# A change to a kernel

A Trainium2 kernel in raw Bass. Each change is traced through the code before it is run; then its result is given, and at the end why.

## The inputs

From the reference program:

~~~python
kernel_name = 'mk_cond_seq_d2_seqx_r8_b1f871'
~~~

The reference program's inputs, by name, type and shape:

~~~text
x: float32 [2, 512, 128]
cond_1024: float32 [2, 128]
L0_cond_norm1_w: float32 [128]
L0_cond_film1_w: float32 [128, 256]
L0_cond_film1_b: float32 [256]
L0_cond_q_w: float32 [128, 128]
L0_cond_q_b: float32 [128]
L0_cond_k_w: float32 [128, 128]
L0_cond_k_b: float32 [128]
L0_cond_v_w: float32 [128, 128]
L0_cond_v_b: float32 [128]
L0_cond_proj_w: float32 [128, 128]
L0_cond_proj_b: float32 [128]
L0_cond_norm2_w: float32 [128]
L0_cond_film2_w: float32 [128, 256]
L0_cond_film2_b: float32 [256]
L0_cond_mlp_w1: float32 [128, 512]
L0_cond_mlp_b1: float32 [512]
L0_cond_mlp_w2: float32 [512, 128]
L0_cond_mlp_b2: float32 [128]
L1_cond_W_ada: float32 [128, 128]
L1_cond_b_ada: float32 [128]
L1_cond_ln1_g: float32 [128]
L1_cond_ln1_b: float32 [128]
L1_cond_Wqkv: float32 [3072, 128]
L1_cond_qn_g: float32 [64]
L1_cond_qn_b: float32 [64]
L1_cond_kn_g: float32 [64]
L1_cond_kn_b: float32 [64]
L1_cond_Wout: float32 [128, 1024]
L1_cond_mlp_g: float32 [128]
L1_cond_mlp_b: float32 [128]
L1_cond_Wgate: float32 [8, 128]
L1_cond_fc1s: float32 [8, 512, 128]
L1_cond_b1s: float32 [8, 512]
L1_cond_fc2s: float32 [8, 128, 512]
L1_cond_b2s: float32 [8, 128]
~~~

## The kernel

This version passes the check below. Parts that the changes do not touch are left out, as marked.

~~~python
from contextlib import ExitStack
import concourse.bass as bass
from concourse import mybir
P = 128
F32 = mybir.dt.float32
F32R = mybir.dt.float32r
BF16 = mybir.dt.bfloat16
I32 = mybir.dt.int32
ALU = mybir.AluOpType
ACT = mybir.ActivationFunctionType
AX = mybir.AxisListType.X
BYTES = {F32: 4, F32R: 4, BF16: 2, I32: 4}
# ... lines 13 to 25 left out
def film_attention_then_expert_choice(
# ... lines 27 to 30 left out
    B, N, D = x.shape
    TOK = B * N
    TC = TOK // P
    NC = N // P
    HD = qn_g.shape[0]
    H = Wqkv.shape[0] // 3 // HD
    WC = Wqkv.shape[0] // P
    KC = H * HD // P
    HID = mlp_w1.shape[1]
    HC = HID // P
    E, DD, _ = fc1s.shape
# ... lines 42 to 45 left out
    PAIRS = 3
    RUN = 2 * PAIRS * B
    assert UNITS % RUN == 2 * PER
    EPS0, EPS1 = 1e-6, 1e-5
# ... lines 50 to 56 left out
    with ctx:
# ... lines 58 to 67 left out
        def sem(name):
            return ctx.enter_context(nc.semaphore(name))
        pair0 = ctx.enter_context(nc.psum_tensor("pair0", [P, 2, 512], F32))
        bank = [pair0[:, 0, :], pair0[:, 1, :]]
# ... lines 72 to 77 left out
        ident = keep("ident", [P, P])
# ... lines 79 to 94 left out
        wgate_T = keep("wgate_T", [P, E])
# ... lines 96 to 108 left out
        xn = early("xn", [P, TC, D])
# ... lines 110 to 115 left out
        x_mid = early("x_mid", [P, TC, D])
# ... lines 117 to 130 left out
        wgate = early("wgate", [E, D])
# ... lines 132 to 135 left out
        wqkv_raw = early("wqkv_raw", [P, WC, D])
# ... lines 137 to 153 left out
        v_s = loop("v_s", [P, 2 * PAIRS, NC, D + 1])
        kq32 = loop("kq32", [P, 2, N // 2])
        q_s = loop("q_s", [P, PAIRS, 2, N], F32R)
        k_s = loop("k_s", [P, PAIRS, 2, N], F32R)
        k_low = loop("k_low", [P, PAIRS, 2, N], F32R)
        q_shift = loop("q_shift", [P, PAIRS, 2, N], F32R)
# ... lines 160 to 197 left out
        w_rows = Area(area_start + 20 * E * D)("w_rows", [E, 2, N])
        w_slot = moe("w_slot", [P, E])
        early_in, late_in, film1_in, film2_in, wada_in, x_loaded, qkv_in, bcast_in, mlp_in, wqkv_in, wout_in, fc_in = (
            sem(n) for n in ("early_in", "late_in", "film1_in", "film2_in", "wada_in", "x_loaded", "qkv_in", "bcast_in", "mlp_in",
                             "wqkv_in", "wout_in", "fc_in"))
        proj_in = sem("proj_in")
        consts = sem("consts")
        act_step, dve_step, pool_step = sem("act_step"), sem("dve_step"), sem("pool_step")
        cols_T, cols_ready, cond_exp, silu_ready, film1_done, ada_done, affine_ready = (
            sem(n) for n in ("cols_T", "cols_ready", "cond_exp", "silu_ready", "film1_done",
                             "ada_done", "affine_ready"))
        norm_in, norm_sq, norm_ss, norm_rstd, norm_done, norm_T, h_act, h_dve, h_split = (
            sem(n) for n in ("norm_in", "norm_sq", "norm_ss", "norm_rstd", "norm_done", "norm_T",
                             "h_act", "h_dve", "h_split"))
        xpb_ready, xmb_ready = sem("xpb_ready"), sem("xmb_ready")
        qkv0_done, q0_ready, k0_ready, v0_ready = (
            sem(n) for n in ("qkv0_done", "q0_ready", "k0_ready", "v0_ready"))
        s0_done, max0_done, exp0_done, p0_ready, pT0_done, pT0_copied, o0_done, o0_copied, proj0_done, mid_ready = (
            sem(n) for n in ("s0_done", "max0_done", "exp0_done", "p0_ready", "pT0_done", "pT0_copied",
                             "o0_done", "o0_copied", "proj0_done", "mid_ready"))
        u0_done, gelu0_done, y0_done = sem("u0_done"), sem("gelu0_done"), sem("y0_done")
        wT_done, wT_copied, w_split = (sem(n) for n in ("wT_done", "wT_copied", "w_split"))
        centring_ready, centre_ready = sem("centring_ready"), sem("centre_ready")
        qkv_done, sq_done, qk_taken, mean_ready, rstd_done, normed, v_placed = (
            sem(n) for n in ("qkv_done", "sq_done", "qk_taken", "mean_ready", "rstd_done", "normed", "v_placed"))
        kqT_done, kq_affine, highs_done, lows_done, q_hi_moved, split_done, o_normed = (
            sem(n) for n in ("kqT_done", "kq_affine", "highs_done", "lows_done", "q_hi_moved", "split_done",
                             "o_normed"))
        o_rec_done = sem("o_rec_done")
        sq_summed = sem("sq_summed")
# ... lines 228 to 234 stand in the diff
        tn_means, tn_ss, tn_scale, tn_done, tn_high, tn_diff, tn_split = (
            sem(n) for n in ("tn_means", "tn_ss", "tn_scale", "tn_done", "tn_high", "tn_diff", "tn_split"))
        digit_step, cmp_done, count_done = sem("digit_step"), sem("cmp_done"), sem("count_done")
        masks_ready, ranks_done, taken_ready, slots_done, slots_ready, hots_done, gate_split = (
            sem(n) for n in ("masks_ready", "ranks_done", "taken_ready", "slots_done", "slots_ready",
                             "hots_done", "gate_split"))
        fcT_done, fcT_copied = sem("fcT_done"), sem("fcT_copied")
        xg_done, xg_ready, wslot_done, wslot_ready, hotT_done, hotT_copied = (
            sem(n) for n in ("xg_done", "xg_ready", "wslot_done", "wslot_ready", "hotT_done",
                             "hotT_copied"))
        w_rows_done, w_rows_copied = sem("w_rows_done"), sem("w_rows_copied")
        sum_copied, sumT_done = sem("sum_copied"), sem("sumT_done")
        fc1_done, gelu_done, fc2_done, y_ready, sum_done, final_ready, stored = (
            sem(n) for n in ("fc1_done", "gelu_done", "fc2_done", "y_ready", "sum_done", "final_ready",
                             "stored"))
        def banks_of(p):
            return {1: pair0, 3: pair4}.get(p, pair) if isinstance(p, int) else pair
        def in_banks(p):
            return banks_of(p)[:, :, :].rearrange("p a (c w) -> p (a c) w", c=2)
        def piece_at(t, p_in, lo=0, hi=P):
            half = p_in % 2 * (N // 2)
            return t[lo:hi, p_in // 2 % PAIRS, :, half:half + N // 2]
        def kq_from(p):
            return kq_second[:, :, :] if isinstance(p, int) and p in (1, 3) else kq32[:, :, :]
        def turn_bank(p):
            return bank[3] if isinstance(p, int) and p < 2 else bank[1]
        def pair_free(p, p_in):
            return 4 * (p - 4) if p_in % 2 == 0 else 4 * (p - 5)
        def due(u, lo, hi):
            return not isinstance(u, int) or lo <= u <= hi
# ... lines 265 to 274 left out
        QK_BANKS, WOUT_BANKS, V_BANKS = 2 * KC // 4, KC // 4, H // 4
        W_BANKS = QK_BANKS + WOUT_BANKS + V_BANKS
        SPLITS = QK_BANKS + V_BANKS
        def weight_bank(n):
            return bank[7] if n < QK_BANKS + WOUT_BANKS else bank[5 + n % 2]
        def weight_part(t, n):
            if n < QK_BANKS:
                kind, h0 = (1, 0)[n * 4 // KC], n * 8 % H
                return t[:, h0:h0 + 8, kind * HD:kind * HD + HD]
            m = n - QK_BANKS - WOUT_BANKS
            h0 = m // 2 * 8
            return t[:, h0:h0 + 8, 2 * HD:2 * HD + D].rearrange("p (k t) d -> p t k d", t=2)[:, m % 2, :, :]
        def weight_psum(n):
            return weight_bank(n)[:, :].rearrange("p (h d) -> p h d", d=HD if n < QK_BANKS else D)
# ... lines 289 to 306 left out
        def _(sp):
            for dst, src in early_loads:
                sp.dma_start(dst, src).then_inc(early_in, 16)
            sp.dma_start(film1[:, :], film1_w).then_inc(film1_in, 16)
            for t, src in ((wq0, q_w), (wk0, k_w), (wv0, v_w)):
                sp.dma_start(t[:, :], src).then_inc(qkv_in, 16)
# ... lines 313 to 318 stand in the diff
            sp.dma_start(film2[:, :], film2_w).then_inc(film2_in, 16)
            sp.dma_start(wp0[:, :], proj_w).then_inc(proj_in, 16)
            sp.dma_start(w10[:, :], mlp_w1).then_inc(mlp_in, 16)
# ... lines 322 to 327 stand in the diff
            sp.dma_start(fc1_raw[:, :, :, :], fc1s.rearrange("e (c p) d -> p e c d", p=P)).then_inc(fc_in, 16)
            sp.dma_start(fc2_raw[:, :, :], fc2s.rearrange("e d h -> d e h")).then_inc(fc_in, 16)
            sp.dma_start(b2_all[:, :, :], b2s.unsqueeze(0).to_broadcast([P, E, D])).then_inc(fc_in, 16)
            for half in range(2):
                sp.wait_ge(final_ready, half + 1)
                sp.dma_start(out[half].rearrange("(c p) d -> p c d", p=P),
                             final[:, half * NC:half * NC + NC, :]).then_inc(stored, 16)
            sp.wait_ge(stored, 32)
        @block.gpsimd
        def _(pool):
            steps = [0]
            def link(ins):
                steps[0] += 1
                ins.then_inc(pool_step, 1)
                pool.wait_ge(pool_step, steps[0])
            link(pool.memset(ident[:, :], 0.0))
            pool.affine_select(out=ident[:, :], in_=ident[:, :], compare_op=ALU.not_equal, fill=1.0, base=0,
                               pattern=[[-1, P]], channel_multiplier=1).then_inc(consts, 1)
            pool.memset(minus_half[:, :], -0.5).then_inc(consts, 1)
            link(pool.memset(head_eps[:, :], HD * EPS1))
            link(pool.memset(ones_bf[:, :], 1.0))
# ... lines 349 to 353 left out
            link(pool.memset(centring[:, :], 0.0))
            link(pool.memset(centring[0:HD, 0:HD], -1.0 / HD))
            link(pool.memset(centring[HD:P, HD:P], -1.0 / HD))
            pool.tensor_tensor(centring[:, :], centring[:, :], ident[:, :], ALU.add).then_inc(centring_ready, 1)
            pool.wait_ge(centring_ready, 1)
            link(pool.tensor_scalar(minus_ident[:, :], ident[:, :], -1.0, None, ALU.mult))
            link(pool.memset(own_chunk[:, :, :], 0.0))
            link(pool.affine_select(out=own_chunk[:, :, :], in_=own_chunk[:, :, :], compare_op=ALU.not_equal, fill=1.0,
                                    base=0, pattern=[[-1, NC], [0, P]], channel_multiplier=1))
            def norm_scale(k, b, eps):
                pool.wait_ge(norm_ss, 2 * k + b + 1)
                at = slice(b * NC, b * NC + NC)
                link(pool.tensor_scalar(meansq[:, at], sumsq[:, at], 1.0 / D, eps, ALU.mult, ALU.add))
                pool.tensor_tensor(rstd[:, at], meansq[:, at], minus_half[:, at], ALU.pow).then_inc(norm_rstd, 1)
            norm_scale(0, 0, EPS0)
            norm_scale(0, 1, EPS0)
            pool.wait_ge(x_loaded, 16)
            pool.wait_ge(bcast_in, 48)
            pool.wait_ge(norm_done, 2)
# ... lines 373 to 385 stand in the diff
                                   mb0[:, :].unsqueeze(1).to_broadcast([P, NC, D]), ALU.add).then_inc(xmb_ready, 1)
            norm_scale(2, 0, EPS1)
            def piece_scale(p, p_in, lows_before):
                wait(pool, sq_summed, p + 1)
                wait(pool, lows_done, 2 * lows_before)
                wait(pool, rstd_done, p)
# ... lines 392 to 396 left out
                pool.tensor_tensor(qk_rstd[:, p_in % 2, :, :].rearrange("p c t -> p (c t)"),
                                   qk_ms[:, :, :].rearrange("p c t -> p (c t)"),
                                   minus_half[:, 0:2 * NC], ALU.pow).then_inc(rstd_done, 1)
            def piece_low(p, p_in, scales_before):
                wait(pool, highs_done, p + 1)
                wait(pool, rstd_done, scales_before)
                wait(pool, st_done, pair_free(p, p_in))
                for lo, dst in ((HD, q_s), (0, k_low)):
                    hi = lo + HD
                    pool.tensor_tensor(piece_at(dst, p_in, lo, hi), kq32[lo:hi, :, :],
                                       piece_at(k_s, p_in, lo, hi).bitcast(F32), ALU.subtract)\
                        .then_inc(lows_done, 1)
            def piece_norm(p, p_in):
                wait(pool, rstd_done, p + 1)
# ... lines 411 to 416 left out
            def time(u, r, head):
                if due(u, 0, UNITS - 3):
                    piece_norm(u + 2, r + 2)
                if due(u, 0, UNITS - 3):
# ... lines 421 to 441 stand in the diff
            link(pool.tensor_tensor(rstd[:, :], meansq[:, :], minus_half[:, :], ALU.pow))
            pool.tensor_tensor(shift[:, :], centre[:, :], rstd[:, :], ALU.mult).then_inc(tn_scale, 1)
# ... lines 444 to 450 stand in the diff
                   .then_inc(norm_sq, 1)
            square(x_in, 0)
            square(x_in, 1)
            act.wait_ge(cols_ready, 1)
            act.activation(silu[:, 0, :], cols[:, 0:B], ACT.Exp, scale=-1.0).then_inc(cond_exp, 1)
            def into_h(k):
# ... lines 457 to 459 left out
                act.activation(h_T[:, 0:N], bank[1][:, :], ACT.Identity, bias=affine[:, k, 1, 0:1],
                               scale=affine[:, k, 0, 0:1]).then_inc(h_act, 1)
            into_h(0)
            for b in range(B):
                act.wait_ge(qkv0_done, 3 * b + 2)
                act.activation(kT0[:, b * N:b * N + N], bank[5 + b][:, :], ACT.Identity, bias=col("k_b"))\
                   .then_inc(k0_ready, 1)
            def turned0(g):
                act.wait_ge(pT0_done, g + 1)
                wait(act, o0_done, g - 1)
                act.activation(pT0[:, g % 2, :, :].rearrange("p c n -> p (c n)"), bank[3 + g % 2][:, :],
                               ACT.Copy).then_inc(pT0_copied, 1)
            def copy_weights(n):
                act.wait_ge(wT_done, n + 1)
                if n < QK_BANKS or n >= QK_BANKS + WOUT_BANKS:
                    act.activation(weight_part(w_hi, n), weight_psum(n), ACT.Copy).then_inc(wT_copied, 1)
                else:
                    m = n - QK_BANKS
                    act.activation(wout_T[:, 4 * m:4 * m + 4, :].rearrange("p c d -> p (c d)"),
                                   weight_bank(n)[:, :], ACT.Copy).then_inc(wT_copied, 1)
            for g in range(TC):
# ... lines 481 to 486 left out
                if 1 <= g <= QK_BANKS + WOUT_BANKS:
                    copy_weights(g - 1)
            turned0(TC - 2)
            act.wait_ge(mid_ready, 1)
            square(x_mid, 0)
            turned0(TC - 1)
            act.wait_ge(exp0_done, TC)
            act.activation(table_call[:, 0:1], minus_half[:, 0:1], ACT.Gelu)
            copy_weights(QK_BANKS + WOUT_BANKS)
# ... lines 496 to 502 stand in the diff
                act.activation(u0[:, c, b * N:b * N + N], bank[3 + n % 2][:, :], ACT.Gelu,
# ... lines 504 to 517 stand in the diff
                               bank[1][:, half * (N // 2):(half + 1) * (N // 2)], ACT.Identity,
                               bias=affine[:, 2, 1, 0:1], scale=affine[:, 2, 0, 0:1]).then_inc(h_act, 1)
            act.activation(table_call[:, 0:1], minus_half[:, 0:1], ACT.Exp)
            def piece_square(p):
# ... lines 522 to 525 left out
            def piece_copy(p, p_in):
                wait(act, normed, p - 1)
                act.activation(qk_raw[:, p_in % 2, :, :], in_banks(p)[:, :, 0:2 * HD], ACT.Copy)\
                   .then_inc(qk_taken, 1)
            def piece_v(p, p_in):
                wait(act, pv_done, pair_free(p, p_in))
                heads, chunks = p_in // 2 % PAIRS * 2, p_in % 2 * 2
                act.activation(v_s[:, heads:heads + 2, chunks:chunks + 2, 0:D],
                               in_banks(p)[:, :, 2 * HD:2 * HD + D].rearrange("p (c h) d -> p h c d", h=2), ACT.Copy)\
                   .then_inc(v_placed, 1)
            def piece_affine(p):
# ... lines 537 to 542 stand in the diff
                wait(act, highs_done, p + 1)
                act.activation(piece_at(q_s, p_in, 0, HD), piece_at(k_s, p_in, HD, P).bitcast(F32), ACT.Copy)\
                   .then_inc(q_hi_moved, 1)
            def q_high_beside(p, p_in):
                wait(act, q_hi_moved, p + 1)
                wait(act, st_done, pair_free(p, p_in))
# ... lines 549 to 556 stand in the diff
                act.activation(piece_at(k_s, p_in, HD, P), piece_at(k_s, p_in, 0, HD).bitcast(F32), ACT.Copy)\
                   .then_inc(split_done, 1)
            def keys_exp(u, k):
                wait(act, st_done, 4 * u + k + 1)
                wait(act, pv_done, 4 * u + k - 1)
                act.activation(probs_T[:, k % 2, :], bank[2 + k % 2][:, :], ACT.Exp).then_inc(exp_done, 1)
            def time(u, r, head):
# ... lines 564 to 567 left out
                if isinstance(u, int) and u == 2:
# ... lines 569 to 579 left out
                    q_high(u + 2, r + 2)
                if back:
                    keys_exp(u - 1, 3)
                if turning:
# ... lines 584 to 599 stand in the diff
            act.wait_ge(norm_T, 6)
            for half in range(2):
                at = half * (N // 2)
                act.activation(h_T[:, N + at:N + at + N // 2], bank[2][:, at:at + N // 2], ACT.Identity,
# ... lines 604 to 624 left out
            for b in range(B):
# ... lines 626 to 629 left out
                if b == 0:
                    act.wait_ge(xaT_done, 1)
                    act.activation(xa_T[:, 0:N], bank[6], ACT.Copy).then_inc(xaT_act, 1)
# ... lines 633 to 639 left out
            def copy_experts(n):
                act.wait_ge(fcT_done, n + 1)
                dst = fc1_T[:, n, :] if n < E else fc2_T[:, n - E, :, :].rearrange("p c d -> p (c d)")
                act.activation(dst, bank[1 + n % 4][:, :], ACT.Copy).then_inc(fcT_copied, 1)
# ... lines 644 to 649 left out
            for half in range(2):
                at = slice(half * NC, half * NC + NC)
                act.wait_ge(tn_done, NC * (half + 1))
                act.activation(tn_hi[:, at, :], tn[:, at, :], ACT.Copy).then_inc(tn_high, 1)
# ... lines 654 to 683 left out
            act.activation(sum_T[:, 0:N], bank[7], ACT.Copy).then_inc(sum_copied, 1)
        @block.vector
        def _(dve):
            steps = [0]
            def link(ins):
                steps[0] += 1
                ins.then_inc(dve_step, 1)
                dve.wait_ge(dve_step, steps[0])
# ... lines 692 to 695 left out
            def scaled(k, b, src):
                dve.wait_ge(norm_rstd, 2 * k + b + 1)
                at = slice(b * NC, b * NC + NC)
                dve.tensor_tensor(xn[:, at, :], src[:, at, :], spread(rstd[:, at], [P, NC, D]), ALU.mult)\
                   .then_inc(norm_done, 1)
            def into_h(k):
                dve.wait_ge(norm_T, 2 * k + 2)
                dve.tensor_scalar(h_T[:, N:TOK], bank[2][:, :], affine[:, k, 0, 1:2], affine[:, k, 1, 1:2],
# ... lines 704 to 709 left out
            link(dve.tensor_scalar(silu[:, 0, :], silu[:, 0, :], 1.0, None, ALU.add))
            link(dve.reciprocal(silu[:, 1, :], silu[:, 0, :]))
            dve.tensor_tensor(silu[:, 2, :], silu[:, 1, :], cols[:, 0:B], ALU.mult).then_inc(silu_ready, 1)
            scaled(0, 0, x_in)
            def film_affine(k, film, fb, w):
                link(dve.tensor_scalar(affine[:, k, 0, :], film[:, 0:B], col(fb), 1.0, ALU.add, ALU.add))
                dve.tensor_scalar(affine[:, k, 0, :], affine[:, k, 0, :], col(w), None, ALU.mult)
                link(dve.tensor_scalar(affine[:, k, 1, :], film[:, B:2 * B], col(fb, 1), None, ALU.add))
# ... lines 718 to 720 left out
            scaled(0, 1, x_in)
            def late_cols():
                dve.wait_ge(cols_T, 2)
                link(dve.tensor_copy(cols[:, EARLY:NROWS], bank[0][:, 0:NROWS - EARLY]))
# ... lines 725 to 728 left out
            def late_affine():
# ... lines 730 to 733 left out
                link(dve.tensor_scalar(affine[:, 2, 1, :], bank[0][:, 8:8 + B], col("b_ada"), col("ln1_b"),
# ... lines 735 to 738 left out
            for b in range(B):
                dve.wait_ge(qkv0_done, 3 * b + 1)
                dve.tensor_scalar(qT0[:, b * N:b * N + N], bank[3 + b][:, :], col("q_b"), float(D) ** -0.5,
                                  ALU.add, ALU.mult).then_inc(q0_ready, 1)
                dve.wait_ge(qkv0_done, 3 * b + 3)
                dve.tensor_tensor(v0[:, b * NC:b * NC + NC, :],
                                  bank[(7, 0)[b]][:, :].rearrange("p (c d) -> p c d", d=D),
                                  vb0[:, :].unsqueeze(1).to_broadcast([P, NC, D]), ALU.add).then_inc(v0_ready, 1)
            def attended0(b):
                dve.wait_ge(o0_done, NC * (b + 1))
                dve.tensor_copy(oT0[:, b * N:b * N + N], bank[5 + b][:, :]).then_inc(o0_copied, 1)
            def batch_out0(b):
                dve.wait_ge(proj0_done, b + 1)
                dve.wait_ge(xpb_ready, 1)
                dve.tensor_tensor(x_mid[:, b * NC:b * NC + NC, :], x_in[:, b * NC:b * NC + NC, :],
                                  bank[(7, 0)[b]][:, :].rearrange("p (c d) -> p c d", d=D), ALU.add)\
                   .then_inc(mid_ready, 1)
            def weights_low(n):
                dve.wait_ge(wT_copied, n + 1)
                dve.tensor_tensor(weight_part(w_lo, n), weight_psum(n), weight_part(w_hi, n).bitcast(F32),
                                  ALU.subtract).then_inc(w_split, 1)
            for g in range(TC + 1):
                if g < TC:
# ... lines 762 to 775 stand in the diff
                    late_affine()
                if g == NC + 2:
                    attended0(0)
# ... lines 779 to 794 stand in the diff
                dve.wait_ge(xmb_ready, b + 1)
                link(dve.tensor_tensor(x_att[:, at, :], x_mid[:, at, :],
                                       bank[(7, 4)[b]][:, :].rearrange("p (c d) -> p c d", d=D), ALU.add))
                link(dve.tensor_reduce(centre[:, at], x_att[:, at, :], AX, ALU.add, negate=True))
            def split_h(lo, hi):
                at = slice(lo, hi)
                link(dve.tensor_copy(h_hi[:, at], h_T[:, at]))
                dve.tensor_tensor(h_lo[:, at], h_T[:, at], h_hi[:, at].bitcast(F32), ALU.subtract)\
                   .then_inc(h_split, 1)
            at = slice(0, NC)
            block_out(0)
# ... lines 806 to 812 stand in the diff
                split_h(half * (N // 2), (half + 1) * (N // 2))
            def piece_ss(p):
                wait(dve, sq_done, p + 1)
                wait(dve, mean_ready, p)
                dve.tensor_reduce(qk_ss[:, :, :], qk_sq[:, :, :, :], AX, ALU.add).then_inc(sq_summed, 1)
            def piece_norm(p, p_in):
                wait(dve, rstd_done, p + 1)
# ... lines 820 to 824 left out
            def piece_high(p, p_in):
                wait(dve, kq_affine, p + 1)
                wait(dve, st_done, pair_free(p, p_in))
                dve.tensor_copy(piece_at(k_s, p_in), kq_from(p)).then_inc(highs_done, 1)
            def low_here(p, lo, dst):
                wait(dve, highs_done, p + 1)
                return dve.tensor_tensor(piece_at(dst, p, lo, lo + HD), kq_from(p)[lo:lo + HD, :, :],
                                         piece_at(k_s, p, lo, lo + HD).bitcast(F32), ALU.subtract)
            def row_max(u, c):
                wait(dve, s_done, 4 * u + c + 1)
                if c == 0:
                    wait(dve, shift_done, u)
                dve.tensor_reduce(negmax[:, c:c + 1], bank[0][:, :], AX, ALU.max, negate=True).then_inc(max_done, 1)
# ... lines 838 to 844 stand in the diff
            def unit_out(u, r, half):
                if half == 0:
                    sums = pair4[:, :, 0:2 * (D + 1)].rearrange("p b (t w) -> p b t w", w=D + 1)[:, :, :, D:D + 1]
# ... lines 848 to 877 left out
            piece_ss(1)
            piece_norm(0, 0)
            block_out(1)
# ... lines 881 to 893 stand in the diff
            row_max(0, 1)
            dve.wait_ge(h_act, 6)
            split_h(N + N // 2, TOK)
# ... lines 897 to 909 left out
            low_here(3, HD, q_s).then_inc(q_low_done, 1)
# ... lines 911 to 920 left out
            dve.tensor_copy(xa_T[:, N:TOK], bank[6]).then_inc(xaT_dve, 1)
            logits = bank[7][:, 0:TC * E].rearrange("p (c e) -> p c e", e=E)
            dve.wait_ge(logits_done, 1)
            link(dve.tensor_reduce(gate_m[:, 0, :], logits, AX, ALU.max))
            dve.tensor_tensor(gate_x[:, :, :], logits, spread(gate_m[:, 0, :], [P, TC, E]), ALU.subtract)\
               .then_inc(logits_sub, 1)
            dve.wait_ge(gate_exp, 1)
            link(dve.tensor_reduce(gate_m[:, 0, :], gate_x[:, :, :], AX, ALU.add))
            link(dve.reciprocal(gate_m[:, 1, :], gate_m[:, 0, :]))
            link(dve.tensor_tensor(gate[:, :, :], gate_x[:, :, :], spread(gate_m[:, 1, :], [P, TC, E]), ALU.mult))
            over = lambda t: t.unsqueeze(1).to_broadcast([P, TC, E])
            counts = bank[0][:, 0:CANDS * E].rearrange("p (c e) -> p c e", e=E)
            INITS, OPS = 1 + 2 * CANDS, 7
            def settle(n, slot):
                done = INITS + OPS * n
                dve.wait_ge(digit_step, done - 1)
                for half in range(2):
                    at = slice(half * NC, half * NC + NC)
                    dve.tensor_tensor(at_least[:, at, :, :],
                                      gate[:, at, :].unsqueeze(2).to_broadcast([P, NC, CANDS, E]),
                                      cand[:, :, :].bitcast(F32).unsqueeze(1).to_broadcast([P, NC, CANDS, E]),
# ... lines 942 to 947 left out
                dve.tensor_tensor(next_base[:, :, :], next_offset[:, :, :],
                                  thr[:, :].unsqueeze(1).to_broadcast([P, CANDS, E]), ALU.bitwise_or)\
# ... lines 950 to 971 left out
            link(dve.tensor_copy(gate_r[:, :, :, 0], gate[:, :, :]))
            dve.tensor_tensor(gate_r[:, :, :, 1], gate[:, :, :], gate_r[:, :, :, 0].bitcast(F32), ALU.subtract)\
               .then_inc(gate_split, 1)
            dve.wait_ge(ranks_done, 1)
            link(dve.tensor_scalar(need[:, :], bank[0][:, 0:E], -1.0, float(CAP), ALU.mult, ALU.add))
            ranks = bank[0][:, 64:64 + TC * E].rearrange("p (c e) -> p c e", e=E)
            link(dve.tensor_tensor(rank[:, :, :], ranks, over(need[:, :]), ALU.is_lt))
            link(dve.tensor_tensor(rank[:, :, :], rank[:, :, :], ties[:, :, :], ALU.mult))
# ... lines 980 to 983 left out
            link(dve.scalar_tensor_tensor(out=slot_of[:, :, :].rearrange("p c e -> p (c e)"),
# ... lines 985 to 989 left out
            for c in range(TC):
                dve.tensor_tensor(onehot[:, c, :, :], iota_row[:, :].unsqueeze(1).to_broadcast([P, E, CAP]),
                                  spread(slot_of[:, c, :], [P, E, CAP]), ALU.is_equal).then_inc(hots_done, 1)
            def copy_weights(q):
                dve.wait_ge(w_rows_done, q + 1)
                dve.tensor_copy(w_rows[:, q, :], bank[7 - q][0:E, :]).then_inc(w_rows_copied, 1)
# ... lines 996 to 1002 left out
            copy_weights(0)
            for e in range(E):
# ... lines 1005 to 1007 left out
                link(dve.tensor_tensor(y_sum[:, e % 2, :], b2_all[:, e, :], bank[3 + e % 2][:, 0:D], ALU.add))
                link(dve.tensor_scalar(y_hi[:, e, :], y_sum[:, e % 2, :], w_slot[:, e:e + 1], None, ALU.mult))
                dve.scalar_tensor_tensor(out=y_lo[:, e, :], in0=y_sum[:, e % 2, :], scalar=w_slot[:, e:e + 1],
                                         in1=y_hi[:, e, :].bitcast(F32), op0=ALU.mult, op1=ALU.subtract)\
                   .then_inc(y_ready, 1)
                if e == 1:
                    copy_weights(1)
            dve.wait_ge(sum_done, 2)
            dve.wait_ge(sum_copied, 1)
            dve.tensor_copy(sum_T[:, N:TOK], bank[5][:, :]).then_inc(sum_copied, 1)
# ... lines 1018 to 1021 left out
                   .then_inc(final_ready, 1)
        @block.tensor
        def _(pe):
            def turn4(dst, srcs):
# ... lines 1026 to 1034 stand in the diff
                for part in range(2):
                    last = pe.matmul(dst[:, B * part:B * part + B], w[:, part * D:part * D + D],
# ... lines 1037 to 1042 stand in the diff
                pe.wait_ge(v0_ready, 2)
                pe.transpose(bank[0][:, 0:NROWS - EARLY], late_rows[:, :],
                             ident[0:NROWS - EARLY, 0:NROWS - EARLY])
                pe.transpose(bank[0][:, P:2 * P], wada[:, :], ident[:, :]).then_inc(cols_T, 1)
# ... lines 1047 to 1053 left out
            def turn_norm(k, b):
                pe.wait_ge(norm_done, 2 * k + b + 1)
                turn4(bank[1 + b], [xn[:, b * NC + c, :] for c in range(NC)])\
                    .then_inc(norm_T, 1)
            turn_norm(0, 0)
            turn_norm(0, 1)
# ... lines 1060 to 1062 left out
            for b in range(B):
                hb = h_T[:, b * N:b * N + N]
# ... lines 1065 to 1073 left out
            def scores0(g):
# ... lines 1075 to 1078 left out
                pe.matmul(bank[1 + g % 2][:, :], qT0[:, g * P:g * P + P], kT0[:, b * N:b * N + N],
                          start=True, stop=True).then_inc(s0_done, 1)
            def turn0(g):
# ... lines 1082 to 1085 left out
                turn4(bank[3 + g % 2], [p0[:, g % 2, c * P:c * P + P] for c in range(NC)]).then_inc(pT0_done, 1)
# ... lines 1087 to 1103 left out
            def make_weights(n):
                dst = weight_bank(n)
                if n == 0:
                    pe.wait_ge(wqkv_in, 16)
                    pe.wait_ge(v0_ready, 1)
                    pe.wait_ge(centring_ready, 1)
                elif n <= QK_BANKS + WOUT_BANKS:
                    pe.wait_ge(wT_copied, n)
                    pe.wait_ge(w_split, min(n, QK_BANKS))
                if n < QK_BANKS:
                    for c in range(4):
                        last = pe.matmul(dst[:, c * P:c * P + P], wqkv_raw[:, 4 * n + c, :], centring[:, :],
                                         start=True, stop=True)
                elif n < QK_BANKS + WOUT_BANKS:
                    if n == QK_BANKS:
                        pe.wait_ge(wout_in, 32)
                    at = (n - QK_BANKS) * 4
                    last = turn4(dst, [wout[:, (at + c) * P:(at + c + 1) * P] for c in range(4)])
                else:
                    m = n - QK_BANKS - WOUT_BANKS
                    if m < 2:
                        pe.wait_ge(o0_copied, m + 1)
                    else:
                        pe.wait_ge(w_split, QK_BANKS + m - 1)
                    for k in range(4):
                        h = m // 2 * 8 + 2 * k + m % 2
                        part = slice(h % 2 * HD, h % 2 * HD + HD)
                        last = pe.matmul(dst[:, k * D:k * D + D], wqkv_raw[part, 2 * KC + h // 2, :],
                                         wout_T[part, h // 2, :], start=True, stop=True)
                last.then_inc(wT_done, 1)
            for g in range(TC + 3):
# ... lines 1135 to 1143 left out
                    late_products()
                if 1 <= g <= QK_BANKS + WOUT_BANKS:
                    make_weights(g - 1)
                if g == NC + 3:
# ... lines 1148 to 1155 stand in the diff
                pe.matmul(bank[3 + n % 2][:, :], w10[:, c * P:c * P + P], h_T[:, b * N:b * N + N],
                          start=True, stop=True).then_inc(u0_done, 1)
            def down0(b, chunks):
                pe.wait_ge(gelu0_done, HC * (b + 1))
                pe.wait_ge(mid_ready, b + 1)
                for c in chunks:
                    for k in range(HC):
                        last = pe.matmul(bank[(7, 4)[b]][:, c * D:c * D + D],
                                         u0[:, k, (b * NC + c) * P:(b * NC + c + 1) * P], w20[:, k, :],
# ... lines 1165 to 1184 stand in the diff
            pe.wait_ge(wT_copied, W_BANKS + 1)
            def project(p, p_in, head):
                if not (isinstance(p, int) and p in (1, 3)):
                    taken = 3 if isinstance(p, int) and p == 4 else p
# ... lines 1189 to 1198 left out
            def turn_piece(p, p_in):
# ... lines 1200 to 1202 left out
                turn4(turn_bank(p), [qk_n[:, p_in % 2, 2 * c + h, :, :].rearrange("p t d -> p (t d)")
                                     for h in range(2) for c in range(2)]).then_inc(kqT_done, 1)
            def scores(u, r, c):
# ... lines 1206 to 1208 left out
                pair_at, h = r // 2 % PAIRS, r % 2
                pe.matmul(bank[0][:, :], q_s[:, pair_at, h, c * P:c * P + P], k_s[:, pair_at, h, :],
                          start=True, stop=True).then_inc(s_done, 1)
            def shifts(u, r):
                wait(pe, max_done, 4 * u + 4)
                if not (isinstance(u, int) and u == 0):
                    wait(pe, kq_affine, (u + 3) if due(u, 0, UNITS - 3) else UNITS)
                pe.transpose(bank[1][0:NC, 0:P], negmax[:, :], ident[:, :]).then_inc(shift_done, 1)
            def scores_T(u, r, k):
                pair_at, h, at = r // 2 % PAIRS, r % 2, slice(k * P, k * P + P)
                wait(pe, exp_done, 4 * u + k - 1)
                pe.matmul(bank[2 + k % 2][:, :], k_s[:, pair_at, h, at], q_s[:, pair_at, h, :], start=True, stop=False)
                if k == 0:
                    wait(pe, lows_done, 2 * (u + 2 - r % 2))
                    wait(pe, q_beside, u + 2 - r % 2)
                    wait(pe, shift_copied, u + 1)
                pe.matmul(bank[2 + k % 2][:, :], k_low[:, pair_at, h, at], q_shift[:, pair_at, h, :],
                          start=False, stop=True).then_inc(st_done, 1)
            def mix(u, r, k):
                wait(pe, exp_done, 4 * u + k + 1)
                if k == 0:
                    wait(pe, v_placed, 4 if isinstance(u, int) and u == 0 else u + 2 - r % 2)
                for c in range(NC):
                    if k == 0 and c % 2 == 0:
                        wait(pe, o_normed, 2 * u - 1 + c // 2)
                    last = pe.matmul(pair4[:, c // 2, c % 2 * (D + 1):(c % 2 + 1) * (D + 1)],
                                     probs_T[:, k % 2, c * P:c * P + P], v_s[:, r % (2 * PAIRS), k, :],
# ... lines 1236 to 1264 left out
                    shifts(u, r)
                if back:
                    mix(u - 1, r - 1, 3)
            project(0, 0, 0)
# ... lines 1269 to 1277 stand in the diff
            keep_busy(9)
            scores(0, 0, 0)
            turn_norm(2, 1)
            pe.wait_ge(kq_affine, 2)
            keep_busy(1, bank[3])
            scores(0, 0, 1)
            keep_busy(2, bank[3])
# ... lines 1285 to 1288 left out
            project(3, 3, 0)
            scores(0, 0, 3)
            keep_busy(2, bank[3])
# ... lines 1292 to 1298 stand in the diff
            scores(1, 1, 1)
            project(4, 4, 2)
            turn_piece(3, 3)
# ... lines 1302 to 1311 left out
            def turn_tokens(b):
# ... lines 1313 to 1315 left out
                turn4(bank[6], [x_att[:, b * NC + c, :] for c in range(NC)]).then_inc(xaT_done, 1)
            def logits(b):
                pe.wait_ge((xaT_act, xaT_dve)[b], 1)
                for c in range(b * NC, b * NC + NC):
                    last = pe.matmul(bank[7][:, c * E:c * E + E], xa_T[:, c * P:c * P + P], wgate_T[:, :],
# ... lines 1321 to 1327 left out
            def turn_experts(n):
# ... lines 1329 to 1331 left out
                turn4(bank[1 + n % 4], src).then_inc(fcT_done, 1)
            def tn_difference(q):
# ... lines 1334 to 1336 left out
                dst = bank[5 + q % 2][:, 0:2 * D]
                pe.matmul(dst, ident[:, :], tn[:, at, :].rearrange("p t d -> p (t d)"), start=True, stop=False)
                pe.matmul(dst, minus_ident[:, :], tn_hi[:, at, :].rearrange("p t d -> p (t d)"),
# ... lines 1340 to 1352 left out
            def before(at, mask, done):
                flat = lambda lo, hi: bank[0][:, at + lo * E:at + hi * E]
                pe.matmul(flat(0, TC), before_bf[:, :], mask[:, :, :].rearrange("p c e -> p (c e)"),
# ... lines 1356 to 1471 left out
~~~

## The check

Each version is built for the chip and then run in the instruction-level simulator with its race detector on. The run must end, and the outputs must be finite and agree with the reference within bounds. A version can fail by a data race, a semaphore race, a deadlock, NaN or inf, wrong values, a read of memory that it has not written, or a refusal by the build. The simulator fills memory that was never written with NaN and refuses most reads of bytes that still belong to an earlier tile.

## Change 1, to the kernel above

~~~diff
--- before.py
+++ after.py
@@ -228,7 +228,7 @@
         s_done, max_done, shift_done, shift_copied, st_done, exp_done, pv_done, q_beside = (
             sem(n) for n in ("s_done", "max_done", "shift_done", "shift_copied", "st_done", "exp_done", "pv_done",
                              "q_beside"))
-        tiles_ready, q_low_done = sem("tiles_ready"), sem("q_low_done")
+        first_slot_set, tiles_ready, q_low_done = sem("first_slot_set"), sem("tiles_ready"), sem("q_low_done")
         xaT_done, xaT_act, xaT_dve, logits_done, logits_sub, gate_exp, gate_ready = (
             sem(n) for n in ("xaT_done", "xaT_act", "xaT_dve", "logits_done", "logits_sub", "gate_exp",
                              "gate_ready"))
@@ -313,6 +313,7 @@
             for t, src in ((vb0, v_b), (pb0, proj_b), (mb0, mlp_b2)):
                 sp.dma_start(t[:, :], src.rearrange("(a d) -> a d", a=1).to_broadcast([P, D]))\
                   .then_inc(bcast_in, 16)
+            sp.dma_start(wqkv_raw[:, :, :], Wqkv.rearrange("(c p) d -> p c d", p=P)).then_inc(wqkv_in, 16)
             sp.dma_start(wada[:, :], W_ada).then_inc(wada_in, 16)
             for dst, src in late_loads:
                 sp.dma_start(dst, src).then_inc(late_in, 16)
@@ -322,6 +323,11 @@
             sp.dma_start(w20[:, :, :], mlp_w2.rearrange("(c p) d -> p c d", p=P)).then_inc(mlp_in, 16)
             sp.dma_start(wout[:, :], Wout).then_inc(wout_in, 16)
             sp.dma_start(wgate[:, :], Wgate).then_inc(wout_in, 16)
+            sp.wait_ge(first_slot_set, 2)
+            for t in (k_low, q_shift):
+                flat = t[HD:P, :, :, :].bitcast(F32).rearrange("p s h n -> p s (h n)")
+                sp.dma_start(flat[:, 1:PAIRS, :], flat[:, 0:1, :].to_broadcast([P - HD, PAIRS - 1, 2 * N]))\
+                  .then_inc(tiles_ready, 16)
             sp.wait_ge(qkv_done, 1)
             sp.wait_ge(h_split, 4)
             sp.wait_ge(wT_copied, W_BANKS + 1)
@@ -373,13 +379,14 @@
             bias = lambda t: t[:, :].unsqueeze(1).to_broadcast([P, TC, D])
             pool.tensor_tensor(x_in[:, :, :], x_in[:, :, :], bias(pb0), ALU.add).then_inc(xpb_ready, 1)
             pool.wait_ge(xpb_ready, 1)
-            link(pool.memset(k_low[HD:P, :, :, :].bitcast(F32), 0.0))
-            link(pool.memset(k_low[HD:HD + NC, :, :, :].bitcast(F32), 1.0))
-            link(pool.memset(q_shift[HD:P, :, :, :].bitcast(F32), 0.0))
-            pool.memset(v_s[:, :, :, D:D + 1], 1.0).then_inc(tiles_ready, 1)
-            norm_scale(1, 0, EPS0)
-            norm_scale(1, 1, EPS0)
+            link(pool.memset(k_low[HD:P, 0, :, :].bitcast(F32), 0.0))
+            link(pool.memset(v_s[:, :, :, D:D + 1], 1.0))
+            pool.memset(k_low[HD:HD + NC, 0, :, :].bitcast(F32), 1.0).then_inc(first_slot_set, 1)
+            pool.wait_ge(first_slot_set, 1)
+            pool.memset(q_shift[HD:P, 0, :, :].bitcast(F32), 0.0).then_inc(first_slot_set, 1)
+            pool.wait_ge(first_slot_set, 2)
             for b in range(B):
+                norm_scale(1, b, EPS0)
                 at = slice(b * NC, b * NC + NC)
                 pool.wait_ge(norm_done, 3 + b)
                 pool.tensor_tensor(x_mid[:, at, :], x_mid[:, at, :],
@@ -421,21 +428,25 @@
                     piece_low(u + 2, r + 2, u + 3)
                 if due(u, 0, UNITS - 4):
                     piece_scale(u + 3, r + 3, u + 3)
+            def low_k(p):
+                pool.wait_ge(highs_done, p + 1)
+                pool.wait_ge(rstd_done, min(p + 2, 5))
+                pool.tensor_tensor(piece_at(k_low, p, 0, HD), kq_from(p)[0:HD, :, :],
+                                   piece_at(k_s, p, 0, HD).bitcast(F32), ALU.subtract).then_inc(lows_done, 2)
             piece_scale(0, 0, 0)
             piece_scale(1, 1, 0)
             at = slice(NC, TC)
             pool.wait_ge(centre_ready, 1)
             pool.tensor_tensor(xn[:, at, :], x_att[:, at, :], spread(centre[:, at], [P, NC, D]), ALU.add)\
                 .then_inc(norm_in, 1)
+            low_k(0)
             norm_scale(2, 1, EPS1)
+            low_k(1)
             piece_scale(2, 2, 2)
             piece_scale(3, 3, 2)
             piece_low(2, 2, 4)
             piece_scale(4, 4, 3)
-            pool.wait_ge(highs_done, 4)
-            pool.wait_ge(rstd_done, 5)
-            pool.tensor_tensor(piece_at(k_low, 3, 0, HD), kq_from(3)[0:HD, :, :],
-                               piece_at(k_s, 3, 0, HD).bitcast(F32), ALU.subtract).then_inc(lows_done, 2)
+            low_k(3)
             every_time(pool, time)
             pool.wait_ge(tn_ss, TC)
             link(pool.tensor_scalar(meansq[:, :], sumsq[:, :], 1.0 / D, EPS1, ALU.mult, ALU.add))
@@ -444,7 +455,6 @@
         @block.scalar
         def _(act):
             act.dma_start(x_in[:, :, :], x.rearrange("b (c p) d -> p (b c) d", p=P)).then_inc(x_loaded, 16)
-            act.dma_start(wqkv_raw[:, :, :], Wqkv.rearrange("(c p) d -> p c d", p=P)).then_inc(wqkv_in, 16)
             act.wait_ge(x_loaded, 16)
             def square(src, b):
                 act.activation(sq0[:, b * NC:b * NC + NC, :], src[:, b * NC:b * NC + NC, :], ACT.Square)\
@@ -496,7 +506,6 @@
             into_h(1)
             act.wait_ge(mid_ready, 2)
             square(x_mid, 1)
-            copy_weights(QK_BANKS + WOUT_BANKS + 1)
             def gelu0(n):
                 b, c = n // HC, n % HC
                 act.wait_ge(u0_done, n + 1)
@@ -504,14 +513,14 @@
                                bias=col("mlp_b1", c)).then_inc(gelu0_done, 1)
             for n in range(HC):
                 gelu0(n)
-            for n in range(QK_BANKS + WOUT_BANKS + 2, W_BANKS):
+            for n in range(QK_BANKS + WOUT_BANKS + 1, W_BANKS):
                 copy_weights(n)
-            act.wait_ge(wT_done, W_BANKS + 1)
-            act.activation(wgate_T[:, :], bank[6][:, 0:E], ACT.Copy).then_inc(wT_copied, 1)
             act.wait_ge(norm_in, 1)
             square(xn, 0)
             for n in range(HC, 2 * HC):
                 gelu0(n)
+            act.wait_ge(wT_done, W_BANKS + 1)
+            act.activation(wgate_T[:, :], bank[6][:, 0:E], ACT.Copy).then_inc(wT_copied, 1)
             act.wait_ge(norm_T, 5)
             for half in range(2):
                 act.activation(h_T[:, half * (N // 2):(half + 1) * (N // 2)],
@@ -537,6 +546,8 @@
                 wait(act, kqT_done, p + 1)
                 if not (isinstance(p, int) and p == 1):
                     wait(act, lows_done, 4 if isinstance(p, int) and p == 3 else 2 * p)
+                if isinstance(p, int) and p in (2, 3):
+                    act.wait_ge(q_low_done, p - 1)
                 act.activation(kq_from(p).rearrange("p h n -> p (h n)"), turn_bank(p)[:, :], ACT.Identity,
                                bias=col("kq_b"), scale=col("kq_g")).then_inc(kq_affine, 1)
             def q_high(p, p_in):
@@ -549,8 +560,8 @@
                 act.activation(piece_at(q_shift, p_in, 0, HD), piece_at(q_s, p_in, 0, HD).bitcast(F32), ACT.Copy)\
                    .then_inc(q_beside, 1)
             def k_high_beside(p, p_in):
-                if isinstance(p, int) and p == 3:
-                    act.wait_ge(q_low_done, 1)
+                if isinstance(p, int) and p in (0, 1, 3):
+                    act.wait_ge(q_low_done, min(p + 1, 3))
                 else:
                     wait(act, lows_done, 2 * p + 1)
                 wait(act, q_hi_moved, p + 1)
@@ -584,16 +595,16 @@
                     k_high_beside(u + 2, r + 2)
                 if arriving:
                     piece_v(u + 3, r + 3)
-            act.wait_ge(tiles_ready, 1)
+            act.wait_ge(tiles_ready, 32)
             for p in range(2):
                 piece_square(p)
                 piece_copy(p, p)
                 piece_v(p, p)
             piece_affine(0)
+            act.wait_ge(norm_in, 2)
+            square(xn, 1)
             q_high(0, 0)
             piece_affine(1)
-            act.wait_ge(norm_in, 2)
-            square(xn, 1)
             k_high_beside(0, 0)
             q_high(1, 1)
             k_high_beside(1, 1)
@@ -762,14 +773,14 @@
                     dve.wait_ge(s0_done, g + 1)
                     dve.tensor_reduce(soft0[:, g, 0:1], bank[1 + g % 2][:, :], AX, ALU.max, negate=True)\
                        .then_inc(max0_done, 1)
+                if 2 <= g <= QK_BANKS + 1:
+                    weights_low(g - 2)
                 if g:
                     k = g - 1
                     dve.wait_ge(exp0_done, k + 1)
                     link(dve.reciprocal(soft0[:, k, 2:3], soft0[:, k, 1:2]))
                     dve.tensor_scalar(p0[:, k % 2, :], p0[:, k % 2, :], soft0[:, k, 2:3], None, ALU.mult)\
                        .then_inc(p0_ready, 1)
-                if 2 <= g <= QK_BANKS + 1:
-                    weights_low(g - 2)
                 if g == 2:
                     late_cols()
                 if g == 4:
@@ -779,16 +790,14 @@
                 if g == NC + 4:
                     batch_out0(0)
             sum_squares(1, 0)
+            scaled(1, 0, x_mid)
             attended0(1)
-            scaled(1, 0, x_mid)
             batch_out0(1)
             weights_low(QK_BANKS + WOUT_BANKS)
             sum_squares(1, 1)
+            scaled(1, 1, x_mid)
             weights_low(QK_BANKS + WOUT_BANKS + 1)
-            scaled(1, 1, x_mid)
             into_h(1)
-            for n in range(QK_BANKS + WOUT_BANKS + 2, W_BANKS):
-                weights_low(n)
             def block_out(b):
                 at = slice(b * NC, b * NC + NC)
                 dve.wait_ge(y0_done, b + 1)
@@ -806,7 +815,9 @@
             link(dve.tensor_scalar(centre[:, at], centre[:, at], 1.0 / D, None, ALU.mult))
             dve.tensor_tensor(xn[:, at, :], x_att[:, at, :], spread(centre[:, at], [P, NC, D]), ALU.add)\
                .then_inc(norm_in, 1)
+            weights_low(QK_BANKS + WOUT_BANKS + 2)
             sum_squares(2, 0)
+            weights_low(QK_BANKS + WOUT_BANKS + 3)
             scaled(2, 0, xn)
             for half in range(2):
                 dve.wait_ge(h_act, 3 + half)
@@ -838,7 +849,7 @@
             def shift_row(u, r):
                 wait(dve, shift_done, u + 1)
                 if isinstance(u, int) and u == 0:
-                    dve.wait_ge(tiles_ready, 1)
+                    dve.wait_ge(tiles_ready, 32)
                 dve.tensor_tensor(q_shift[HD:HD + NC, r // 2 % PAIRS, r % 2, :].rearrange("p (c n) -> p c n", c=NC),
                                   bank[1][0:NC, 0:P].unsqueeze(1).to_broadcast([NC, NC, P]), own_chunk[:, :, :],
                                   ALU.mult).then_inc(shift_copied, 1)
@@ -881,13 +892,11 @@
             dve.tensor_scalar(centre[:, NC:TC], centre[:, NC:TC], 1.0 / D, None, ALU.mult).then_inc(centre_ready, 1)
             piece_norm(1, 1)
             piece_high(0, 0)
-            low_here(0, HD, q_s).then_inc(lows_done, 1)
-            low_here(0, 0, k_low).then_inc(lows_done, 1)
+            low_here(0, HD, q_s).then_inc(q_low_done, 1)
             sum_squares(2, 1)
             piece_high(1, 1)
-            low_here(1, HD, q_s).then_inc(lows_done, 1)
+            low_here(1, HD, q_s).then_inc(q_low_done, 1)
             scaled(2, 1, xn)
-            low_here(1, 0, k_low).then_inc(lows_done, 1)
             row_max(0, 0)
             dve.wait_ge(h_act, 5)
             split_h(N, N + N // 2)
@@ -1026,9 +1035,14 @@
                 for n, s in enumerate(srcs):
                     last = pe.transpose(dst[:, n * P:n * P + P], s, ident[:, :])
                 return last
+            def keep_busy(times, dst=bank[5]):
+                for _ in range(times):
+                    turn4(dst, [ident[:, :]] * 4)
             pe.wait_ge(consts, 1)
+            keep_busy(4)
             pe.wait_ge(early_in, 16 * len(early_loads))
             pe.transpose(bank[0][:, 0:EARLY], early_rows[:, :], ident[0:EARLY, 0:EARLY]).then_inc(cols_T, 1)
+            keep_busy(2)
             pe.wait_ge(cols_ready, 1)
             pe.wait_ge(film1_in, 16)
             def film_products(dst, w):
@@ -1037,6 +1051,7 @@
                                      cols[:, 0:B], start=True, stop=True)
                 return last
             film_products(bank[4], film1).then_inc(film1_done, 1)
+            keep_busy(1)
             def late_turns():
                 pe.wait_ge(late_in, 16 * len(late_loads))
                 pe.wait_ge(wada_in, 16)
@@ -1148,8 +1163,8 @@
                     pe.wait_ge(wT_copied, QK_BANKS + WOUT_BANKS)
                     proj0(0)
             make_weights(QK_BANKS + WOUT_BANKS)
+            turn_norm(1, 0)
             proj0(1)
-            make_weights(QK_BANKS + WOUT_BANKS + 1)
             def up0(n):
                 b, c = n // HC, n % HC
                 wait(pe, gelu0_done, n - 1)
@@ -1165,20 +1180,20 @@
                                          start=(k == 0), stop=(k == HC - 1))
                 if c == NC - 1:
                     last.then_inc(y0_done, 1)
-            turn_norm(1, 0)
             pe.wait_ge(mlp_in, 32)
             pe.wait_ge(h_act, 2)
             for n in range(HC):
                 up0(n)
+            make_weights(QK_BANKS + WOUT_BANKS + 1)
             turn_norm(1, 1)
             down0(0, range(NC))
             for n in range(QK_BANKS + WOUT_BANKS + 2, W_BANKS):
                 make_weights(n)
-            pe.wait_ge(w_split, SPLITS)
-            pe.transpose(bank[6][:, 0:E], wgate[:, :], ident[0:E, 0:E]).then_inc(wT_done, 1)
             pe.wait_ge(h_dve, 2)
             for n in range(HC, 2 * HC):
                 up0(n)
+            pe.wait_ge(w_split, SPLITS)
+            pe.transpose(bank[6][:, 0:E], wgate[:, :], ident[0:E, 0:E]).then_inc(wT_done, 1)
             turn_norm(2, 0)
             down0(1, range(NC // 2))
             pe.wait_ge(h_split, 1)
@@ -1269,9 +1284,6 @@
             pe.wait_ge(h_split, 2)
             project(1, 1, 0)
             down0(1, range(NC // 2, NC))
-            def keep_busy(times, dst=bank[5]):
-                for _ in range(times):
-                    turn4(dst, [ident[:, :]] * 4)
             turn_piece(0, 0)
             keep_busy(3)
             turn_piece(1, 1)
@@ -1292,7 +1304,7 @@
             shifts(0, 0)
             scores(1, 1, 0)
             keep_busy(1, bank[3])
-            pe.wait_ge(tiles_ready, 1)
+            pe.wait_ge(tiles_ready, 32)
             scores_T(0, 0, 0)
             turn_piece(2, 2)
             scores_T(0, 0, 1)
~~~

### Trace

Step 1. Inventory, in diff order.
- Adds semaphore `first_slot_set`.
- SP: the `wqkv_raw` load moves there from ACT (`wqkv_in`). Two new DMAs copy slot 0 of `k_low` and `q_shift`, partitions HD:P, to slots 1 and 2 (`tiles_ready`, 32 in all).
- Pool: the `k_low` and `q_shift` memsets now cover slot 0 only, and `norm_scale(1, b)` moves into the loop over b.
- Pool: `low_k(p)` is new, for p = 0, 1, 3, and adds 2 to `lows_done` each time.
- ACT: `copy_weights(QK_BANKS + WOUT_BANKS + 1)` and the `wgate_T` copy come later. `piece_affine` and `k_high_beside` wait on `q_low_done`. `square(xn, 1)` comes earlier.
- DVE: `weights_low` and `scaled(1, b)` are reordered. The two `k_low` subtractions are gone, and the q lows now count in `q_low_done`.
- PE: `keep_busy` is defined earlier and also called on bank 5 near the start; `turn_norm(1, 0)`, `make_weights` and the `wgate` turn move.

Step 2. Do the slot copies have their source and order? Pool links the zero memset of `k_low` and the `v_s` memset, puts ones in `k_low[HD:HD + NC, 0]` (count 1), waits for 1, then clears `q_shift` slot 0 (count 2). SP waits for 2. Both DMAs name each destination element once; the source repeats, which is allowed. Partitions step in dim 0 only. Readers wait for 32, the full sum of two DMAs, so both have landed. `shift_row` writes `q_shift` slot 0 only after 32, hence after the DMA's read. `low_k` writes partitions 0:HD, apart from the copied half. The `v_s` column is ordered through `pool_step`, `first_slot_set` and `tiles_ready`. These orders hold.

Step 3. Does `norm_scale(1, b)` in the loop block? For b = 0 it waits `norm_ss` 3, given by DVE's `sum_squares(1, 0)`; then `norm_done` 3 comes from `scaled(1, 0)`, which needs `norm_rstd` 3. For b = 1 the counts are 4, 4, 4. DVE issues `sum_squares(1, 0)`, `scaled(1, 0)`, later `sum_squares(1, 1)`, `scaled(1, 1)`. No ring.

Step 4. PE's `turn_norm(1, 0)` now precedes `proj0(1)`. It needs `norm_done` 3, whose chain starts at `mid_ready` 1 and ACT's `square(x_mid, 0)`; none of that needs `proj0(1)`. The printed lines show no ring here.

Step 5. V weight banks. n = Q+W, with Q+W = `QK_BANKS + WOUT_BANKS`, is made before `proj0(1)`, the next after the first `up0` group, the others after `down0(0)`. For m = 2, PE waits `w_split` `QK_BANKS + 1`, met by `weights_low(Q+W)` early on DVE. For m = 3 it waits for m = 1's low part, which needs ACT's copy after the first gelus; those need only the first `up0` group. DVE's low parts 2 and 3 stand after `block_out(0)`, whose `y0_done` 1 comes from the `down0(0)` already issued. `wait_ge(w_split, SPLITS)` now follows the second `up0` group, and ACT serves those gelus before its `wgate_T` wait. No ring.

Step 6. Early `keep_busy` reads `ident` after `consts` 1 and writes bank 5. The later QKV matmuls into bank 5 are on the same engine, and matmuls complete in program order. Closed.

Step 7. Are `kq32` and `kq_second` kept until read? `piece_affine(2)` overwrites `kq32` after `lows_done` 4 and `q_low_done` 1, covering `low_k(0)` and the q low of piece 0. `piece_affine(3)` overwrites `kq_second` after `lows_done` 4 and `q_low_done` 2, covering piece 1. `k_high_beside` waits for 1, 2 and 3 at p = 0, 1, 3, which match DVE's three increments. For p = 2 it waits `lows_done` 5: four from `low_k(0)` and `low_k(1)`, one from `piece_low(2)`. The intended totals agree.

Step 8. Can Pool reach those totals? The new lines are:
`pool.wait_ge(highs_done, p + 1)`
`pool.wait_ge(rstd_done, min(p + 2, 5))`
`rstd_done` is raised by `.then_inc(rstd_done, 1)` at the end of `piece_scale`, one per piece. The neighbouring waits fit: `piece_scale(p)` waits for p, `piece_norm(p)` for p + 1, `piece_low(2, 2, 4)` for 4 after four scales. The old wait of 5 came after `piece_scale(4, 4, 3)`. Lines 392 to 396 are left out, but a second increment there would disagree with this one-per-piece counting.

Pool by hand:
- `piece_scale(0, 0, 0)`: `rstd_done` = 1.
- `piece_scale(1, 1, 0)`: `rstd_done` = 2.
- xn tensor op after `centre_ready` 1.
- `low_k(0)`: needs `highs_done` 1 and `rstd_done` min(2, 5) = 2. Met; `lows_done` = 2.
- `norm_scale(2, 1, EPS1)`: touches `norm_rstd`, not `rstd_done`.
- `low_k(1)`: needs `highs_done` 2 and `rstd_done` min(3, 5) = 3. The value is 2.
- `piece_scale(2, 2, 2)`: the third increment, behind the wait on the same queue.

Step 9. Could another engine supply the third count? Every printed increment of `rstd_done` is in Pool's `piece_scale`; `norm_scale` raises `norm_rstd`, and DVE's `piece_norm` only waits on `rstd_done`. The call is direct, `pool.wait_ge`, so the `wait` helper cannot alter the number. Pool's own next instructions must pass this wait before `piece_scale(2, 2, 2)` issues. It waits for itself.

Step 10. What follows from the stop? `lows_done` stays at 2. PE's `scores_T(0, 0, 0)` needs `lows_done` 4 at u = 0, and ACT's `piece_affine(2)` needs 4 too. Both stop, DVE runs out of maxima and later pieces, and SP never sees `final_ready`. Had `low_k(1)` asked for 2, it would have passed; `low_k(3)` asks for 5 after five scales and is sound.

Step 11. Weighing. The slot copies, the moved weight turns and the `q_low_done` split show no race in the printed lines. The fault at `low_k(1)` does not depend on timing: the wait for 3 stands before the only third increment in the same in-order stream. The forecast is a hang on every schedule, with Pool stuck at `rstd_done` 3.

Verdict before the run: it deadlocks (chance of passing: 3 in 100).

### Result

The version deadlocked.

~~~text
DeadlockException: Deadlock detected!
simulate(): machine quiescent with 7 timeline(s) still parked — deadlock:
  Core 0: PL waits for an instruction of its own.
  The program has branches, so an instruction said to be still to come may never run.
  Core 0: PL is stuck at I-297 (EventSemaphore, just before kernel.py:434): rstd_done (Sem161) is 2 and must be >= 3. PL I-305 (TensorTensor, kernel.py:404) would add 1, but comes 5 instructions after this wait, on the same engine; 17 more instructions would add to it.
  Core 0: PE is stuck at I-3333 (EventSemaphore, just before kernel.py:1240): lows_done (Sem167) is 2 and must be >= 4. PL I-298 (TensorTensor, kernel.py:434) would add 2, but comes 1 instruction after I-297, where PL is stuck; 35 more instructions would add to it.
  Core 0: ACT is stuck at I-833 (Activation, kernel.py:573): st_done (Sem177) is 0 and must be >= 1. PE I-3334 (Matmult, kernel.py:1240) would add 1, but comes 1 instruction after I-3333, where PE is stuck; 79 more instructions would add to it.
  Core 0: SP is stuck at I-206 (DMACopy, kernel.py:339): final_ready (Sem225) is 0 and must be >= 1. DVE I-2845 (TensorTensor, kernel.py:1029) would add 1, but comes 478 instructions after I-1988, where DVE is stuck; 1 more instruction would add to it.
  Core 0: DVE is stuck at I-1988 (TensorReduce, kernel.py:828): mean_ready (Sem160) is 2 and must be >= 3. PL I-303 (TensorTensor, kernel.py:400) would add 1, but comes 4 instructions after I-297, where PL is stuck; 17 more instructions would add to it.
~~~

## Trying a fix

Step 8 found it: Pool stops at `rstd_done` 2 against the 3 asked by `low_k(1)`, and `lows_done` stays 2 against PE's 4. The repair must ask `low_k(1)` for 2; moving it behind `piece_scale(2, 2, 2)` fails, because that awaits `lows_done` 4.

~~~diff
--- before.py
+++ after.py
@@ -431,5 +431,5 @@
             def low_k(p):
                 pool.wait_ge(highs_done, p + 1)
-                pool.wait_ge(rstd_done, min(p + 2, 5))
+                pool.wait_ge(rstd_done, 5 if p == 3 else 2)
                 pool.tensor_tensor(piece_at(k_low, p, 0, HD), kq_from(p)[0:HD, :, :],
                                    piece_at(k_s, p, 0, HD).bitcast(F32), ALU.subtract).then_inc(lows_done, 2)
~~~

The waits become 2, 2 and 5, equal to the scales issued before each `low_k` call. `low_k(1)` then raises `lows_done` to 4, which frees `piece_scale(2, 2, 2)`, `piece_affine(2)` and `scores_T(0, 0, 0)`. Later totals of 5 to 8 stay as intended. The stop may have hidden a race in the split between `q_low_done` and `lows_done`, or in the left-out waits before `scores`; the printed orders look sound, so a pass is likelier. Chance of passing: 80 in 100.

The patched version passed the check.

The run confirms that Pool gets past `low_k(1)` and that no second fault stood behind it in the simulator; the patched version was not run on a chip. The patch cures the fault, adds no order and gives up no part of the change. The cause's "must ask `low_k(1)` for 2" is too strong: 2 is the highest threshold that can be met there. The forecast's risk before `scores` guessed at left-out lines.

## Why change 1 failed

A wait cannot be met by an increment behind it in the same engine's stream; the code's order and the message both give this. Before the change DVE made the low parts of pieces 0 and 1 in `low_here`, which has no wait on `rstd_done`, after `piece_norm(1, 1)` had asked for no more than 2, and Pool's one direct wait of 5 followed five scales. A chip would hang too (not run): the Trainium skill, "Debugging Trainium Hangs", names unsatisfiable semaphore waits as a cause.

The trace in hindsight. The forecast was right. Step 8 decided it, and step 9 ruled out another supplier. Step 10 is right on PE but wrong on where ACT stops: the message has it waiting for `st_done` 1 at an Activation, not for `lows_done` 4 in `piece_affine(2)`. It also left out that DVE's stop is a wait for Pool's `mean_ready` 3. The verdict does not depend on either. Step 8 inferred one increment per piece across left-out lines; the reported value of 2 settles that. Steps 4 and 5 rested partly on left-out lines of `scores0`, `turn0` and the weight schedule. The patched version keeps the slot copies, the moved weight turns and the `q_low_done` split, so the closings of steps 2 to 7 stand as far as the check goes.

To carry over. When separate waits are folded into one helper with a formula for the threshold, evaluate it for every call. Compare it with the increments issued before that point on the same engine, plus those that other engines can supply without needing anything that comes after the wait.
